# A change to a kernel

A Trainium2 kernel in raw Bass. Each change is traced through the code before it is run; then its result is given, and at the end why.

## The inputs

From the reference program:

~~~python
kernel_name = 'mk_metaformer_d4_conv_nhwc256_r4_afb31f'
~~~

The reference program's inputs, by name, type and shape:

~~~text
x: float32 [16, 16, 16, 64]
L0_conv_w1: float32 [64]
L0_conv_b1: float32 [1]
L0_conv_w2: float32 [64]
L0_conv_b2: float32 [1]
L0_conv_w3: float32 [64]
L0_conv_b3: float32 [1]
L0_ffn_attention_mask: float32 [8, 1, 1, 1024]
L0_ffn_wr: float32 [64, 1]
L0_ffn_br: float32 [1]
L0_ffn_w1: float32 [64, 256]
L0_ffn_b1: float32 [256]
L0_ffn_w2: float32 [256, 64]
L0_ffn_b2: float32 [64]
L1_conv_om_kernel: float32 [3, 3, 64, 27]
L1_conv_om_bias: float32 [27]
L1_conv_kernel: float32 [576, 64]
L1_conv_bias: float32 [64]
L1_ffn_gate_w: float32 [64, 8]
L1_ffn_gate_b: float32 [8]
L1_ffn_W1: float32 [8, 64, 128]
L1_ffn_b1: float32 [8, 128]
L1_ffn_W2: float32 [8, 128, 64]
L1_ffn_b2: float32 [8, 64]
L2_conv_W: float32 [64, 64]
L2_ffn_router_w: float32 [8, 64]
L2_ffn_w1: float32 [8, 64, 64]
L2_ffn_b1: float32 [8, 64]
L2_ffn_w2: float32 [8, 64, 64]
L2_ffn_b2: float32 [8, 64]
L3_conv_w: float32 [64, 64, 3, 3]
L3_conv_b: float32 [64]
L3_conv_u1: complex64 [64, 1, 1, 1]
L3_conv_u2: complex64 [1, 64, 1, 1]
L3_conv_u3: complex64 [1, 1, 3, 1]
L3_ffn_Wr: float32 [64, 8]
L3_ffn_br: float32 [8]
L3_ffn_ln_g: float32 [8, 64]
L3_ffn_ln_b: float32 [8, 64]
L3_ffn_W1: float32 [8, 64, 256]
L3_ffn_b1: float32 [8, 256]
L3_ffn_W2: float32 [8, 256, 64]
L3_ffn_b2: float32 [8, 64]
~~~

## The kernel

This version passes the check below. Parts that the changes do not touch are left out, as marked.

~~~python
from contextlib import ExitStack
import concourse.bass as bass
from concourse import mybir
F32 = mybir.dt.float32
F32R = mybir.dt.float32r
BF16 = mybir.dt.bfloat16
I32 = mybir.dt.int32
ALU = mybir.AluOpType
ACT = mybir.ActivationFunctionType
AX = mybir.AxisListType
P = 128
C = 64
IMG = 16
NT = 4
BLK = NT * P
PIX = IMG * IMG
E = 8
NB = 8
TAPS = 9
KEEP = PIX // 2 - 1
# ... lines 21 to 26 left out
SPLIT0 = {0: 0, 1: 8, 2: 16, 3: 24, 5: 32, 6: 40, 7: 48}
MOE = {3: 8, 5: 4, 7: 16}
CHUNK0 = {1: 0, 3: 16, 5: 80, 7: 112}
MOE0 = {3: 0, 5: 8, 7: 16}
# ... lines 31 to 36 stand in the diff
    if s == 5:
        return [(c,) for c in range(MOE[s])]
    return [(c, c + 1) for c in range(0, MOE[s], 2)]
def weight_of(s, c):
# ... lines 41 to 46 left out
def metaformer(nc, a, out):
    ctx = ExitStack()
    with ctx:
        def sb(name, shape, dt=F32):
            return ctx.enter_context(nc.sbuf_tensor(name, shape, dt))
        def sem(name):
            return ctx.enter_context(nc.semaphore(name))
        banks = ctx.enter_context(nc.psum_tensor("banks", [P, 8, 512], F32))
        bank = [banks[:, i, :] for i in range(8)]
# ... lines 56 to 58 left out
        VT = [sb(f"VT{u}", [C, BLK]) for u in range(2)]
        VS = [sb(f"VS{u}", [P, BLK], F32R) for u in range(2)]
        region = sb("region", [P, 2 * NT * TAPS * C])
        scratch = sb("scratch", [P, 4096])
        def view(t, start, dims):
            size = 1
            for d in dims:
                size *= d
            ap = t[:, start:start + size]
            if len(dims) == 2:
                return ap.rearrange("p (a b) -> p a b", a=dims[0])
            return ap.rearrange("p (a b c) -> p a b c", a=dims[0], b=dims[1])
        VP = [sb(f"VP{u}", [P, 2, IMG + 2, IMG + 2], F32R) for u in range(2)]
        yt = sb("yt", [P, PIX])
# ... lines 73 to 76 left out
        ident = sb("ident", [P, P])
        fold_quads = sb("fold_quads", [2 * QUAD, QUAD])
        identb = sb("identb", [P, P], BF16)
        ones = sb("ones", [P, PIX])
        neghalf = sb("neghalf", [P, NT])
        euler = sb("euler", [P, NT * E])
        prio = sb("prio", [P, NT, E])
        before = sb("before", [P, 2, PIX])
# ... lines 85 to 102 left out
        Ex = view(scratch, 4 * BLK, (NT, PIX))
# ... lines 104 to 108 left out
        junk = sb("junk", [P, PIX])
# ... lines 110 to 112 left out
        wrow = sb("wrow", [P, BLK])
        wcol = sb("wcol", [P, NT])
        above = sb("above", [P, NT])
        tied = sb("tied", [P, NT])
# ... lines 117 to 129 stand in the diff
        hats = sb("hats", [P, 2, NT * TAPS, IMG])
        rest = sb("rest", [P, 2, NT * TAPS, IMG])
        offs = sb("offs", [P, NT, 2 * TAPS])
        HB = [sb(f"HB{u}", [P, NT * TAPS, HAT], BF16) for u in range(2)]
        HT = sb("HT", [HAT, 2, 2, BLK], BF16)
        XR = sb("XR", [P, 3, BLK])
        S = view(scratch, 0, (3, 2, BLK))
# ... lines 137 to 146 stand in the diff
        wgrow = sb("wgrow", [E, C])
        lng = sb("lng", [E, 2, C])
        lngT = sb("lngT", [P, 2, E])
        hid = view(scratch, 0, (4, BLK))
        lg = sb("lg", [P, NT, E])
        ex = sb("ex", [P, NT, E])
        mx = sb("mx", [P, NT])
        sc = sb("sc", [P, NT, E])
        oh1 = sb("oh1", [P, NT, E])
        oh2 = sb("oh2", [P, NT, E])
        l2 = sb("l2", [P, NT, E])
        zz = sb("zz", [P, NT])
        m2 = sb("m2", [P, NT])
        ex2 = sb("ex2", [P, NT])
        cwf = sb("cwf", [P, NT, E])
# ... lines 162 to 168 stand in the diff
        We = sb("We", [P, C])
        VM = [sb(f"VM{u}", [P, PIX]) for u in range(2)]
        ya = sb("ya", [P, PIX])
        ssq = sb("ssq", [P, NT])
        inv2 = [sb(f"inv2{u}", [P, NT]) for u in range(2)]
        relu = [view(region, 2 * BLK * u, (2, BLK)) for u in range(2)]
        sim = [view(region, 2 * BLK * (2 + u), (2, BLK)) for u in range(2)]
        tval = [sb(f"tval{u}", [P, NT, C]) for u in range(2)]
        Ko = sb("Ko", [C, C, TAPS])
        Ki = sb("Ki", [C, TAPS, C])
        Ki_cols = sb("Ki_cols", [P, TAPS, 2, C], F32R)
        c6b = sb("c6b", [P, C])
        ct = sb("ct", [P, BLK])
# ... lines 182 to 207 left out
        w_loaded = sem("w_loaded")
        w2_zeroed = sem("w2_zeroed")
        vec_step = sem("vec_step")
        pool_step = sem("pool_step")
# ... lines 212 to 217 stand in the diff
        v_turned = sem("v_turned")
        vt_ready = sem("vt_ready")
        var2_ready = sem("var2_ready")
        rstd2_ready = sem("rstd2_ready")
# ... lines 222 to 287 left out
        def bcast(ap, n):
            return row(ap).to_broadcast([n, ap.shape[0]])
# ... lines 290 to 296 left out
        loads = [
# ... lines 298 to 302 left out
            (b1[3][:], a["L1_ffn_b1"].rearrange("e h -> h e")),
            (wgrow[:], a["L2_ffn_router_w"]),
            (b1[5][0:C], a["L2_ffn_b1"].rearrange("(n v) h -> v h n", v=2)[0]),
            (b1[5][C:P], a["L2_ffn_b1"].rearrange("(n v) h -> v h n", v=2)[1]),
            (c6b[:], bcast(a["L3_conv_b"], P)),
            (Wg[7][:], a["L3_ffn_Wr"]), (bg[7][:], bcast(a["L3_ffn_br"], P)),
            (lng[:, 0, :], a["L3_ffn_ln_g"]), (lng[:, 1, :], a["L3_ffn_ln_b"]),
            (W2[7][:].rearrange("h (e j) c -> h e j c", j=2), a["L3_ffn_W2"].rearrange("e (j h) c -> h e j c", j=2)),
            (b1[7][:].rearrange("h (e j) -> h e j", j=2), a["L3_ffn_b1"].rearrange("e (j h) -> h e j", j=2)),
# ... lines 312 to 317 left out
        for rows in (slice(0, C), slice(C, P)):
# ... lines 319 to 348 left out
        def _(sp):
# ... lines 350 to 356 left out
            for dst, src in loads:
                sp.dma_start(dst, src).then_inc(w_loaded, 16)
            with sp.Fori(0, NB) as b:
                sp.wait_ge(block_done, b + (7 * NB + 1 + CREDIT))
                sp.dma_start(out_v[:, bass.ds(b * NT, NT), :], X[:, bass.ds(b * NT, NT), :]).then_inc(stored, 16)
            sp.wait_ge(stored, 16 * NB)
        @block.gpsimd
        def _(pool):
            steps = [0]
            def link(ins):
                steps[0] += 1
                ins.then_inc(pool_step, 1)
                pool.wait_ge(pool_step, steps[0])
# ... lines 370 to 408 left out
            pool.nop().then_inc(consts_ready, 1)
# ... lines 410 to 415 left out
            def sum3(out, v):
                part = [v[:, :, j] if len(v.shape) == 3 else v[:, :, :, j] for j in range(3)]
# ... lines 418 to 445 left out
            def seg1(n):
# ... lines 447 to 452 left out
                pool.nop().then_inc(ch_req, 1)
# ... lines 454 to 467 left out
            def seg2(n):
# ... lines 469 to 474 left out
                pool.nop().then_inc(ch_req, 1)
# ... lines 476 to 478 left out
            def inverse(j, norm, scale):
                if scale is None:
                    link(pool.tensor_scalar(factor(11), norm, 1e-12, None, ALU.add))
                else:
                    link(pool.tensor_scalar(factor(11), norm, scale, 1e-12, ALU.mult, ALU.add))
                link(pool.tensor_tensor(factor(j), factor(11), minus1[:], ALU.pow))
            def seg3(n):
# ... lines 486 to 499 left out
                pool.tensor_scalar(Mm[:].rearrange("p r k -> p (r k)"), msum[:, 0:2 * TAPS], factor(10), None, ALU.mult)
                pool.tensor_scalar(vc[:, 0], dc[:, 1, 0], factor(3), None, ALU.mult)
                pool.tensor_scalar(vc[:, 1], dc[:, 1, 1], factor(3), -1.0, ALU.mult, ALU.mult)
                link(pool.tensor_scalar(va[:], au[:], scl[0:C, 9:10], None, ALU.mult))
                pool.nop().then_inc(ch_req, 1)
            def rewind():
                pool.sem_clear(pool_step)
                steps[0] = 0
            pool.wait_ge(first_loaded, 16 * (2 + len(first_loads)))
            link(pool.tensor_scalar(vb[:, 1:2], vb[:, 1:2], -1.0, None, ALU.mult))
            link(pool.tensor_copy(vc[:], ubc[:].rearrange("p h r -> p r h")))
            pool.nop().then_inc(ch_req, 1)
            pool.wait_ge(ch_act, 2)
            link(pool.tensor_copy(Mm[:].rearrange("p r k -> p (r k)"), msum[:, 0:2 * TAPS]))
            rewind()
            def sigma():
# ... lines 516 to 520 left out
                pool.tensor_tensor(invsig[:], factor(0), factor(1), ALU.mult).then_inc(sig_ready, 1)
# ... lines 522 to 536 left out
            def body(i, s, s_next, wrap):
                for u in range(2):
# ... lines 539 to 541 left out
                    if s not in MOE and first_half:
# ... lines 543 to 545 left out
                    if s in MOE and (u == 0 or not wrap):
# ... lines 547 to 551 left out
                    if s in MOE and first_half:
                        seg1(step)
                    if first_half:
                        seg2(step)
                    if s not in (0, 1) and second_half:
                        seg3(step)
                    if second_half:
# ... lines 559 to 564 stand in the diff
                    powers(MOE0[s], s)
                prep(1, s)
# ... lines 567 to 574 stand in the diff
            def copy_turned(dst, ready):
                for h in range(2):
                    ins = act.activation(dst.rearrange("c (m h n) -> c m h n", m=2, h=2)[:, :, h, :],
                                         bank[6][h * C:(h + 1) * C, 0:2 * P].rearrange("c (m n) -> c m n", m=2), ACT.Copy)
# ... lines 579 to 583 left out
            def prep_router(b, s, u):
                act.wait_ge(v_turned, b + (NB * s + 1 + CREDIT))
                if s == 4:
                    act.activation(VM[u][:], bank[6][:, 0:PIX], ACT.Copy).then_inc(vt_ready, 1)
# ... lines 588 to 615 left out
            def gate_stage(i, s, s_next, wrap):
                for u in range(2):
                    b = i * 2 + u
                    act.wait_ge(a_bias, b + 1)
                    for t in range(NT):
                        ins = act.activation(Ex[:, t, :], bank[2 * u][:, (t // 2) * PIX:(t // 2 + 1) * PIX], ACT.Exp,
# ... lines 622 to 630 left out
            def hidden(i, u, s, c, func, bias):
                per = 2 if s == 1 else MOE[s]
# ... lines 633 to 667 left out
            def ht_out(g, slot, taps):
                act.wait_ge(ht_psum, g + 1)
                act.activation(HT[:, slot, 0:taps, :].rearrange("r k n -> r (k n)"),
                               bank[7][0:HAT, 0:taps * BLK // 2].bitcast(BF16), ACT.Copy).then_inc(ht_ready, 1)
# ... lines 672 to 739 left out
            def gelus(i, u, s, unit):
                per = MOE[s]
                for c in unit:
# ... lines 743 to 746 left out
                    act.activation(hid[:, c % 4, :], bank[c % 2][:, :], ACT.Gelu, bias=b1[s][:, w:w + 1]).then_inc(h_ready, 1)
            def cw_out(m):
                act.wait_ge(cw_turned, m + 1)
                act.activation(cwT[:], bank[4][0:2 * E, :], ACT.Copy).then_inc(cwt_ready, 1)
            def wide_out(p, j):
                act.wait_ge(wide_psum, p + 1)
# ... lines 753 to 758 stand in the diff
            def expert_stage(i, s, s_next, wrap):
                units = units_of(s)
                for u in range(2):
                    m = i * 2 + (MOE0[s] + u)
                    p = i * (2 * PAIRS) + (PAIR0[s] + u * PAIRS)
# ... lines 764 to 790 left out
            def attention_stage(i, s, s_next, wrap):
                for u in range(2):
# ... lines 793 to 795 left out
                    act.activation(ya[:], bank[4 + u][:, 0:PIX], ACT.Copy).then_inc(ya_ready, 1)
# ... lines 797 to 814 left out
            for s, stage in enumerate((expert_stage, attention_stage, expert_stage, conv_stage, expert_stage), 3):
                if s in MOE:
# ... lines 817 to 823 left out
        def _(pe):
            pe.sem_inc(v_turned, CREDIT)
            pe.sem_inc(l2_done, 4)
            pe.sem_inc(s_used, 3)
            pe.wait_ge(consts_ready, 2)
            pe.wait_ge(first_loaded, 16 * (2 + len(first_loads)))
# ... lines 830 to 847 stand in the diff
                ins.then_inc(ch_pe, 1)
            def contract(vec):
                m = bank[6][:, 280:280 + 2 * TAPS]
                pe.matmul(m, vec[:, 0:1].to_broadcast([C, P]), U[:, 0:2, :].rearrange("p r k -> p (r k)"),
                          start=True, stop=False)
                pe.matmul(m, vec[:, 1:2].to_broadcast([C, P]), U[:, 1:3, :].rearrange("p r k -> p (r k)"),
# ... lines 854 to 858 left out
            def slot2(n):
# ... lines 860 to 862 left out
                times(lambda k: Ki[:, k, :], vb)
# ... lines 864 to 868 left out
            pe.wait_ge(set_vec, 1)
            pe.wait_ge(ch_req, 1)
            times(lambda k: Ki[:, k, :], vb)
# ... lines 872 to 874 left out
            def turn_v(b, s, u):
# ... lines 876 to 880 left out
                for m in range(2):
                    ins = pe.transpose(bank[6][:, m * P:(m + 1) * P], V[u][:, 2 * m:2 * m + 2, :].rearrange("p t c -> p (t c)"),
                                       ident[:])
                ins.then_inc(v_turned, 1)
            def turn_xn(b, s, u):
                if s == 7:
                    pe.wait_ge(xn_ready, b + 1)
                    pe.wait_ge(vt_ready, b + (NB * s + 1))
                    for m in range(2):
                        ins = pe.transpose(bank[6][:, m * P:(m + 1) * P], XN[:, 2 * m:2 * m + 2, :].rearrange("p t c -> p (t c)"),
                                           ident[:])
# ... lines 892 to 895 left out
            def prep_ahead(part, i, u, s, s_next, wrap):
                if u == 0 and s_next < 8:
                    part(i * 2 + 2 - wrap, s_next, 0)
                elif u == 1 and not wrap:
                    part(i * 2 + 3, s, 1)
            def exact(out, hi, lo, u):
                pe.matmul(out, hi, VS[u][:], start=True, stop=False)
                return pe.matmul(out, lo, VS[u][:], start=False, stop=True)
# ... lines 904 to 927 left out
            def topk_stage(i, s, s_next, wrap):
                for u in range(2):
# ... lines 930 to 933 left out
                    for c in range(2):
                        pe.wait_ge(h_ready, i * 4 + (2 * u + c + 1))
                        exact(bank[c][:, :], W1_hi[1][:, c, :], W1_lo[1][:, c, :], u).then_inc(h_psum, 1)
# ... lines 937 to 951 left out
            def offsets(v):
                om = pair(OFFS_PAIR)[0:2 * QUAD, 0, :]
                for k in range(TAPS):
                    ins = pe.matmul(om, OMK_cols[:, k, :, :].rearrange("p j f -> p (j f)"), window(v, slice(0, 2), k),
# ... lines 956 to 962 left out
            def turn_output(dst):
                for h in range(2):
                    ins = pe.transpose(dst.rearrange("p (m h c) -> p h m c", m=2, h=2)[:, h], yt[:, h * P:(h + 1) * P], ident[:])
                ins.then_inc(y_turned, 1)
            def z_tile(v, t):
                n = TAPS * C // 2
                for h in range(2):
                    for j, kernel in enumerate((KC_hi, KC_lo)):
# ... lines 971 to 984 left out
            def gather(n, k, v):
                pe.wait_ge(s_ready, n + 1 + 3)
                for h in range(2):
                    for m in range(2):
                        ins = pe.matmul(bank[1][m * C:(m + 1) * C, 0:PIX], Z[v][:, 2 * m + h, k * C:(k + 1) * C],
                                        S[:, k % 3, h, m * PIX:(m + 1) * PIX], start=(k == 0 and h == 0),
# ... lines 991 to 996 stand in the diff
                pe.wait_ge(omt_ready, 1)
                turn_offsets()
                pe.wait_ge(emask_ready, 1)
# ... lines 1000 to 1018 left out
            def deform_stage(i, s, s_next, wrap):
                for u in range(2):
# ... lines 1021 to 1115 left out
                    turn_output(bank[1][:, PIX:2 * PIX])
                    if not wrap:
                        turn_offsets()
            def logits(m, s, u):
                for t in range(NT):
                    v = VT[u][:, t * P:(t + 1) * P] if s == 7 else tokens(u, t)
                    ins = pe.matmul(bank[7][:, E * t:E * (t + 1)], v, Wg[s][:], start=True, stop=True)
                ins.then_inc(logits_ready, 1)
            def warm(out, count):
                for _ in range(count):
                    pe.matmul(out, ident[:], before[:].rearrange("p t n -> p (t n)"), start=True, stop=True)
            def first(i, u, s, unit):
                per = MOE[s]
                for c in unit:
# ... lines 1130 to 1132 left out
                    exact(bank[c % 2][:, :], W1_hi[s][:, w, :], W1_lo[s][:, w, :], u % 2).then_inc(h_psum, 1)
            def second(i, u, s, q):
                per, units = MOE[s], units_of(s)
                unit = units[q]
                j = pair_of(s, unit[0])
                p = i * (2 * PAIRS) + (PAIR0[s] + u * PAIRS + j)
# ... lines 1139 to 1149 left out
            def turn_cw(m, p, u):
                pe.wait_ge(cw_ready, m + 1)
                pe.wait_ge(wide_copied, p + 1)
                for t in range(NT):
                    ins = pe.transpose(bank[4][0:2 * E, t * P:(t + 1) * P], cw[u][:, t, :].bitcast(F32), ident[:])
# ... lines 1155 to 1166 left out
                                    start=True, stop=True)
                ins.then_inc(out_psum, 1)
            def expert_start(s):
                if s == 7:
# ... lines 1171 to 1182 stand in the diff
                units = units_of(s)
                for u in range(2):
                    b = i * 2 + u
                    m = b + MOE0[s]
                    p = i * (2 * PAIRS) + (PAIR0[s] + u * PAIRS)
                    more = u == 0 or not wrap
                    for q, unit in enumerate(units):
# ... lines 1190 to 1192 left out
                        if q + 1 < len(units):
                            first(i, u, s, units[q + 1])
# ... lines 1195 to 1212 left out
                    if more:
                        turn_cw(m + 1, p + PAIRS, 1 - u)
                        if s == 7:
                            pe.wait_ge(xt_ready, b + 2)
                        first(i, u + 1, s, units[0])
                    turn_back(b, m, s, u)
            def attention_products(u):
                image = [slice(m * C, (m + 1) * C) for m in range(2)]
                for h in range(2):
                    for m in range(2):
                        ins = pe.matmul(bank[2 * u + m][:, h * PIX:(h + 1) * PIX], VM[u][image[m], h * P:(h + 1) * P],
# ... lines 1224 to 1234 left out
            def attention_stage(i, s, s_next, wrap):
                for u in range(2):
# ... lines 1237 to 1245 left out
                    for j in range(2):
                        for m in range(2):
                            ins = pe.matmul(bank[4 + u][m * C:(m + 1) * C, 0:PIX], tval[u][:, 2 * m + j, :],
                                            sim[u][:, m, j * PIX:(j + 1) * PIX], start=(j == 0), stop=(j == 1),
# ... lines 1250 to 1253 left out
                    for h in range(2):
                        ins = pe.transpose(bank[4 + u][:, PIX + h * P:PIX + (h + 1) * P], ya[:, h * P:(h + 1) * P], ident[:])
                    ins.then_inc(y_ready, 1)
            def convolve(b, u):
                pe.wait_ge(vp_ready, b + (NB + 1))
                pe.wait_ge(yt_ready, b + (NB - 1))
                for k in range(TAPS):
                    ins = pe.matmul(bank[4 + u][:, :], Ki_cols[:, k, :, :].rearrange("p j o -> p (j o)"),
                                    window(u, slice(0, 2), k), start=(k == 0), stop=(k == TAPS - 1))
# ... lines 1263 to 1266 left out
            def conv_stage(i, s, s_next, wrap):
                for u in range(2):
# ... lines 1269 to 1273 left out
                    pe.matmul(bank[2 + u][:, PIX:PIX + 1], ones[0:C, 0:P], ones[0:C, 0:1], start=True, stop=True)
# ... lines 1275 to 1280 left out
            for s, stage in enumerate((gate_stage, topk_stage, deform_stage, expert_stage, attention_stage,
# ... lines 1282 to 1286 left out
                elif s in MOE:
                    expert_start(s)
                elif s == 0:
                    gate_start(s)
                elif s == 4:
                    attention_start(s)
                elif s == 6:
# ... lines 1294 to 1300 stand in the diff
        def _(vec):
            steps = [0]
            def mark(ins):
                steps[0] += 1
                ins.then_inc(vec_step, 1)
            def settle():
                vec.wait_ge(vec_step, steps[0])
            def link(ins):
                mark(ins)
                settle()
            def rewind():
                if steps[0]:
                    settle()
                vec.sem_clear(vec_step)
                steps[0] = 0
# ... lines 1316 to 1322 left out
            for j, k in enumerate((0, 2, 3)):
                w = gcol[:, k:k + 1].to_broadcast([P, P])
                link(vec.tensor_copy(rep_hi[:, j, :], w))
                mark(vec.tensor_tensor(rep_lo[:, j, :], w, rep_hi[:, j, :].bitcast(F32), ALU.subtract))
            mark(vec.tensor_tensor(fold[:], ident[:, 0:C], ident[:, C:P], ALU.add))
            one_of = [ident[0:2 * E, v * E:(v + 1) * E].rearrange("r (e o) -> r e o", o=1).to_broadcast([2 * E, E, C])
                      for v in range(2)]
            mark(vec.tensor_tensor(select[:].rearrange("r j (v c) -> r (j v) c", v=2), one_of[0], one_of[1], ALU.add))
            mark(vec.tensor_tensor(fold_quads[:], ident[0:2 * QUAD, 0:QUAD], ident[0:2 * QUAD, QUAD:2 * QUAD], ALU.add))
# ... lines 1332 to 1337 left out
            mark(vec.tensor_copy(Ki[:, 0:8, :].rearrange("i k o -> i (k o)"), bank[0][0:C, :]))
            mark(vec.tensor_copy(Ki[:, 8, :], bank[1][0:C, 0:C]))
            settle()
            vec.nop().then_inc(set_vec, 1)
# ... lines 1342 to 1377 stand in the diff
                settle()
                for t in range(NT):
                    mark(vec.bn_aggr(moments[:, t, :], stats[:, t, :]))
                settle()
                vec.tensor_scalar(vareps[:], moments[:, :, 1], eps, None, ALU.add).then_inc(ready, 1)
            def prep_stats(b, s):
                if s == 0 and not isinstance(b, int):
                    vec.wait_ge(x_loaded, 16 * (NB - 2))
                stats_of(lambda t: X[:, bass.ds(b * NT + t, 1), :].rearrange("p o c -> p (o c)"), EPS_OF[s], var_ready)
            def prep_norm(b, s, u):
                vec.wait_ge(rstd_ready, b + (NB * s + 1))
                vec.wait_ge(v_turned, b + (NB * s + 1))
                for t in range(NT):
                    place = 2 * (t % 2) + t // 2 if s == 4 else t
                    ins = vec.tensor_scalar(V[u][:, place, :], X[:, bass.ds(b * NT + t, 1), :].rearrange("p o c -> p (o c)"),
                                            moments[:, t, 0:1], rstd[:, t:t + 1], ALU.subtract, ALU.mult)
                ins.then_inc(v_ready, 1)
                if s == 7:
# ... lines 1396 to 1400 left out
                    for t in range(NT):
                        ins = vec.tensor_scalar(XN[:, t, :], V[u][:, t, :], moments[:, t, 0:1], rstd[:, t:t + 1],
                                                ALU.subtract, ALU.mult)
                    ins.then_inc(xn_ready, 1)
            def prep_split(b, s, u):
                if s in SPLIT0:
                    vec.wait_ge(hi_ready, b + (SPLIT0[s] + 1))
                    for h in range(2):
                        part = [VS[u][j * C:(j + 1) * C].rearrange("c (m h n) -> c m h n", m=2, h=2)[:, :, h, :] for j in range(2)]
                        v = bank[6][h * C:(h + 1) * C, 0:2 * P].rearrange("c (m n) -> c m n", m=2)
                        ins = vec.tensor_tensor(part[1], v, part[0].bitcast(F32), ALU.subtract)
                    ins.then_inc(xt_ready if s == 7 else vt_ready, 1)
            def ahead(part, i, u, s, s_next, wrap):
# ... lines 1414 to 1419 left out
                if part is prep_stats:
                    part(b, s2)
                else:
                    part(b, s2, u)
            def xblock(b):
                return X[:, bass.ds(b * NT, NT), :]
            def gate_stage(i, s, s_next, wrap):
                for u in range(2):
                    b = i * 2 + u
                    rows = bank[2 * u][:, :].rearrange("p (m n) -> p m n", m=2)
                    vec.wait_ge(a_rows, b + 1)
                    mark(vec.tensor_reduce(rowmax[:], rows, AX.X, ALU.max))
                    mark(vec.tensor_reduce(rowmin[:], rows, AX.X, ALU.min))
                    mark(vec.tensor_scalar(x1[:], bank[4 + u][:, 0:NT], gbias[:, 1:2], None, ALU.add))
                    settle()
                    mark(vec.tensor_scalar(hi1[:], rowmax[:], gbias[:, 0:1], None, ALU.add))
                    mark(vec.tensor_scalar(lo1[:], rowmin[:], gbias[:, 0:1], None, ALU.add))
                    mark(vec.tensor_scalar(xb1[:], x1[:], gbias[:, 0:1], None, ALU.mult))
                    settle()
                    for m in range(2):
                        mark(vec.tensor_scalar(phi[:, 2 * m:2 * m + 2], x1[:, 2 * m:2 * m + 2], hi1[:, m:m + 1], None, ALU.mult))
                        mark(vec.tensor_scalar(plo[:, 2 * m:2 * m + 2], x1[:, 2 * m:2 * m + 2], lo1[:, m:m + 1], None, ALU.mult))
                    settle()
                    link(vec.tensor_tensor(phi[:], phi[:], plo[:], ALU.max))
                    vec.tensor_tensor(ebias[:], xb1[:], phi[:], ALU.subtract).then_inc(a_bias, 1)
                    ahead(prep_stats, i, u, s, s_next, wrap)
                    vec.wait_ge(a_exp, b + 1)
                    for t in range(NT):
                        m = t // 2
                        mark(vec.scalar_tensor_tensor(junk[:], bank[2 * u + 1][:, m * PIX:(m + 1) * PIX], gbias[:, 2:3],
                                                      Ex[:, t, :], ALU.add, ALU.mult, accum_out=num[:, t:t + 1]))
                        settle()
                    link(vec.reciprocal(den[:], den[:]))
                    vec.tensor_tensor(feats[:], num[:], den[:], ALU.mult).then_inc(a_feat, 1)
# ... lines 1454 to 1456 left out
                    for t in range(NT):
                        xt = X[:, bass.ds(b * NT + t, 1), :].rearrange("p o c -> p (o c)")
                        ins = vec.scalar_tensor_tensor(xt, V[u][:, t, :], gate[:, t:t + 1], xt, ALU.mult, ALU.add)
# ... lines 1460 to 1463 left out
                    rewind()
            def topk_stage(i, s, s_next, wrap):
                for u in range(2):
# ... lines 1467 to 1469 left out
                    for t in range(NT):
                        mark(vec.scalar_tensor_tensor(Ex[:, t, 0:P], wrow[:, t * P:(t + 1) * P], 1.0, ident[:],
                                                      ALU.mult, ALU.mult, accum_out=wcol[:, t:t + 1]))
# ... lines 1473 to 1496 left out
            def hats_distances(b):
# ... lines 1498 to 1504 left out
                vec.nop().then_inc(dist_ready, 1)
                link(vec.tensor_scalar(mask[:], emask[:], 1.0, 0.5, ALU.add, ALU.mult))
                mark(vec.reciprocal(mask[:], mask[:]))
            def hats_masked(b):
# ... lines 1509 to 1513 left out
                vec.nop().then_inc(hat_ready, 1)
            def hats_rest(g, v):
# ... lines 1516 to 1520 left out
                vec.nop().then_inc(hat_ready, 1)
# ... lines 1522 to 1527 left out
            def products(n, k, p):
# ... lines 1529 to 1532 left out
                vec.tensor_tensor(S[:, k % 3], pair(p), xr, ALU.mult).then_inc(s_ready, 1)
            def deform_start(s):
# ... lines 1535 to 1542 left out
                rewind()
            def deform_stage(i, s, s_next, wrap):
                for u in range(2):
# ... lines 1546 to 1576 left out
                    vec.tensor_scalar(yt[:], bank[1][:, 0:PIX], kcb[:], None, ALU.add).then_inc(yt_ready, 1)
                    vec.wait_ge(y_turned, b + 1)
                    vec.tensor_tensor(xblock(b), xblock(b), bank[1][:, PIX:2 * PIX].rearrange("p (t c) -> p t c", t=NT),
                                      ALU.add).then_inc(block_done, 1)
                    rewind()
                    vec.wait_ge(block_done, b + (NB * s + 1 + CREDIT))
            def wide(ap):
                return ap.rearrange("p (t o) -> p t o", o=1).to_broadcast([P, NT, E])
            def choose(m, s):
                vec.wait_ge(logits_ready, m + 1)
                raw = bank[7][:, 0:NT * E].rearrange("p (t e) -> p t e", t=NT)
                if s != 5:
                    link(vec.tensor_tensor(sc[:], raw, bg[s][:].rearrange("p (o e) -> p o e", o=1).to_broadcast([P, NT, E]),
                                           ALU.add))
                    raw = sc[:]
                link(vec.tensor_reduce(mx[:], raw, AX.X, ALU.max))
                link(vec.tensor_tensor(lg[:], raw, wide(mx[:]), ALU.subtract))
                if s == 3:
                    vec.nop().then_inc(lg_ready, 1)
                link(vec.scalar_tensor_tensor(sc[:], lg[:], 0.0, prio[:], ALU.is_equal, ALU.mult))
                link(vec.tensor_reduce(mx[:], sc[:], AX.X, ALU.max))
                link(vec.tensor_tensor(oh1[:], sc[:], wide(mx[:]), ALU.is_equal))
                link(vec.scalar_tensor_tensor(l2[:], oh1[:], -1e30, lg[:], ALU.mult, ALU.add))
                link(vec.tensor_reduce(m2[:], l2[:], AX.X, ALU.max))
                if s != 3:
                    vec.nop().then_inc(lg_ready, 1)
                link(vec.tensor_tensor(oh2[:], l2[:], wide(m2[:]), ALU.is_equal))
                link(vec.tensor_tensor(sc[:], oh2[:], prio[:], ALU.mult))
                link(vec.tensor_reduce(mx[:], sc[:], AX.X, ALU.max))
                link(vec.tensor_tensor(oh2[:], sc[:], wide(mx[:]), ALU.is_equal))
            def weigh(m, s, u):
                vec.wait_ge(ex_ready, m + 1)
                if s == 3:
# ... lines 1610 to 1612 left out
                    link(vec.tensor_tensor(oh1[:], oh1[:], ex[:], ALU.mult))
                else:
                    mark(vec.tensor_scalar(zz[:], ex2[:], 1.0, None, ALU.add))
                    link(vec.tensor_tensor(oh2[:], oh2[:], wide(ex2[:]), ALU.mult))
                    mark(vec.reciprocal(zz[:], zz[:]))
                    link(vec.tensor_tensor(oh1[:], oh1[:], oh2[:], ALU.add))
                link(vec.tensor_tensor(cwf[:], oh1[:], wide(zz[:]), ALU.mult))
                link(vec.tensor_copy(cw[u][:, :, 0:E], cwf[:]))
                vec.tensor_tensor(cw[u][:, :, E:2 * E], cwf[:], cw[u][:, :, 0:E].bitcast(F32), ALU.subtract).then_inc(cw_ready, 1)
            def weight(i, j, s, u):
                per = MOE[s]
                last = max(c for c in range(per) if pair_of(s, c) == j)
                p = i * (2 * PAIRS) + (PAIR0[s] + u * PAIRS + j)
                vec.wait_ge(l2_done, i * (2 * per) + (CHUNK0[s] + u * per + last + 1 + 4))
                vec.wait_ge(wide_copied, p + 2)
                vec.scalar_tensor_tensor(weighted[:] if j else summed[u][:], bank[2 + j % 2][:, :], b2[s][:, j:j + 1],
                                         cwide[:, j, :], ALU.add, ALU.mult).then_inc(pair_used, 1)
                if j:
                    vec.wait_ge(pair_used, p + (PAIR_CREDIT + 1))
                    add = vec.tensor_tensor(summed[u][:], summed[u][:], weighted[:], ALU.add)
                    if j < PAIRS - 1:
                        link(add)
                    else:
# ... lines 1636 to 1645 stand in the diff
                    b = i * 2 + u
                    m = b + MOE0[s]
                    more = u == 0 or not wrap
                    ahead(prep_stats, i, u, s, s_next, wrap)
# ... lines 1650 to 1664 left out
                    rewind()
                    vec.wait_ge(block_done, b + (NB * s + 1 + CREDIT))
            def attention_values(b, u):
                link(vec.tensor_tensor(tmp[:], V[u][:], V[u][:], ALU.mult))
# ... lines 1669 to 1672 left out
                for m in range(2):
                    inv = inv2[u][:].rearrange("p (h m o) -> p h m o", m=2, o=1)[:, :, m].to_broadcast([P, 2, C])
                    ins = vec.tensor_tensor(tval[u][:, 2 * m:2 * m + 2, :],
                                            bank[7 if m == 0 else 6][:, 256:256 + P].rearrange("p (t c) -> p t c", t=2), inv, ALU.mult)
                ins.then_inc(tval_ready, 1)
            def scale_of(u):
                return inv2[u][:].rearrange("p (t o) -> p t o", o=1).to_broadcast([P, NT, C])
            def attention_stage(i, s, s_next, wrap):
                for u in range(2):
# ... lines 1682 to 1687 left out
                    turned = bank[4 + u][:, PIX:2 * PIX].rearrange("p (h m c) -> p h m c", h=2, m=2)
                    link(vec.tensor_tensor(tmp[:].rearrange("p (m h) c -> p h m c", m=2), turned,
                                           inv2[u][:].rearrange("p (h m o) -> p h m o", m=2, o=1).to_broadcast([P, 2, 2, C]), ALU.mult))
                    vec.tensor_tensor(xblock(b), xblock(b), tmp[:], ALU.add).then_inc(block_done, 1)
                    ahead(prep_split, i, u, s, s_next, wrap)
                    rewind()
                    vec.wait_ge(block_done, b + (NB * s + 1 + CREDIT))
            def conv_stage(i, s, s_next, wrap):
                for u in range(2):
# ... lines 1697 to 1700 left out
                    link(vec.tensor_tensor(tmp[:], xblock(b), c6b[:].rearrange("p (o c) -> p o c", o=1).to_broadcast([P, NT, C]),
# ... lines 1702 to 1704 left out
                    vec.scalar_tensor_tensor(xblock(b), bank[2 + u][:, 0:PIX].rearrange("p (t c) -> p t c", t=NT),
                                             invsig[:, 0:1], tmp[:], ALU.mult, ALU.add).then_inc(block_done, 1)
                    ahead(prep_norm, i, u, s, s_next, wrap)
                    ahead(prep_split, i, u, s, s_next, wrap)
                    rewind()
# ... lines 1710 to 1713 left out
            rewind()
            for s, stage in enumerate((gate_stage, topk_stage, deform_stage, expert_stage, attention_stage,
# ... lines 1716 to 1718 left out
                elif s in MOE:
                    expert_start(s)
                else:
                    if s == 1:
                        later_weights()
# ... lines 1724 to 1728 left out
                    rewind()
# ... lines 1730 to 1732 left out
def kernel(**inputs):
# ... lines 1734 to 1739 left out
    for name, value in inputs.items():
# ... lines 1741 to 1752 left out
~~~

## The check

Each version is built for the chip and then run in the instruction-level simulator with its race detector on. The run must end, and the outputs must be finite and agree with the reference within bounds. A version can fail by a data race, a semaphore race, a deadlock, NaN or inf, wrong values, a read of memory that it has not written, or a refusal by the build. The simulator fills memory that was never written with NaN and refuses most reads of bytes that still belong to an earlier tile. The race detector takes semaphore waits and drains, with what follows from them, as order. Queue order serves between TensorE's matmuls and transposes, except in the row-tile case below; on another engine it does not order a compute instruction's write after an earlier compute instruction's read, whatever the distance. It also counts as data races, when nothing orders them, two engines on one PSUM bank and 32-partition quadrant, reads included; two matmuls from different row tiles of one tiling mode into one bank and quadrant; and two Pool instructions in which different Q7 cores both read or both write the same 16 partitions, the cores being counted from each operand's start partition. A wait on an engine's compute instruction covers its earlier compute instructions. Most reads of SBUF or PSUM bytes last written under another tensor's name are refused, padding included.

## Change 1, to the kernel above

~~~diff
--- before.py
+++ after.py
@@ -31,6 +31,8 @@
 PAIRS = E // 2
 PAIR0 = {3: 0, 5: 32, 7: 64}
 STEP0 = {0: 0, 1: 4, 2: 8, 5: 16}
+W1_SLICES = {1: 2, 3: E, 5: E // 2, 7: 2 * E}
+SPLITS = {2: 2, 3: 16, 7: 20}
 CREDIT = 2
 PAIR_CREDIT = 4
 def units_of(s):
@@ -117,13 +119,14 @@
         coef = sb("coef", [P, NT])
         XV = sb("XV", [P, NT, C])
         tmp = sb("tmp", [P, NT, C])
-        OMK = view(scratch, 0, (TAPS, 3 * TAPS))
+        cwide_rows = sb("cwide", [P, PAIRS * BLK])
+        OMK = view(cwide_rows, 1536, (TAPS, 3 * TAPS))
         OMK_cols = sb("OMK_cols", [P, TAPS, 2, QUAD], F32R)
         omb = sb("omb", [2 * QUAD, 1])
         omt = sb("omt", [2 * QUAD, BLK])
-        KC = view(scratch, 256, (TAPS, C))
         KC_hi = sb("KC_hi", [P, TAPS * C], F32R)
         KC_lo = sb("KC_lo", [P, TAPS * C], F32R)
+        KC = sb("KC", [P, TAPS, C])
         kcb = sb("kcb", [P, 1])
         emask = sb("emask", [P, NT, TAPS])
         mask = sb("mask", [P, NT, TAPS])
@@ -137,10 +140,10 @@
         Z = [view(region, u * NT * TAPS * C, (NT, TAPS * C)) for u in range(2)]
         Wg = {3: sb("Wg3", [P, E]), 5: sb("Wg5", [P, E]), 7: sb("Wg7", [C, E])}
         bg = {3: sb("bg3", [P, E]), 7: sb("bg7", [P, E])}
-        W1 = {1: view(region, 0, (2, P)), 3: view(region, 256, (E, P)), 5: view(region, 1280, (E // 2, P)),
-              7: view(region, 1792, (2 * E, P))}
-        W1_hi = {s: sb(f"W1_hi{s}", [P, W1[s].shape[1], P], F32R) for s in W1}
-        W1_lo = {s: sb(f"W1_lo{s}", [P, W1[s].shape[1], P], F32R) for s in W1}
+        W1_hi = {s: sb(f"W1_hi{s}", [P, n, P], F32R) for s, n in W1_SLICES.items()}
+        W1_lo = {s: sb(f"W1_lo{s}", [P, n, P], F32R) for s, n in W1_SLICES.items()}
+        W1 = {1: view(region, 0, (2, P)), 3: view(cwide_rows, 0, (E, P)), 5: view(cwide_rows, 1024, (E // 2, P)),
+              7: sb("W1_7", [P, 2 * E, P])[:]}
         W2 = {3: sb("W2_3", [P, E, C]), 5: sb("W2_5", [P, E // 2, 2 * C]), 7: sb("W2_7", [P, 2 * E, C])}
         b1 = {3: sb("b1_3", [P, E]), 5: sb("b1_5", [P, E // 2]), 7: sb("b1_7", [P, 2 * E])}
         b2 = {3: sb("b2_3", [P, PAIRS]), 5: sb("b2_5", [P, PAIRS]), 7: sb("b2_7", [P, PAIRS])}
@@ -162,7 +165,7 @@
         cw = [sb(f"cw{u}", [P, NT, 2 * E], F32R) for u in range(2)]
         cwT = sb("cwT", [2 * E, BLK], F32R)
         select = sb("select", [2 * E, PAIRS, P], F32R)
-        cwide = sb("cwide", [P, PAIRS, BLK])
+        cwide = cwide_rows[:].rearrange("p (j n) -> p j n", j=PAIRS)
         weighted = sb("weighted", [P, BLK])
         summed = [sb(f"summed{u}", [P, BLK]) for u in range(2)]
         fold = sb("fold", [P, C])
@@ -212,6 +215,7 @@
         consts_ready = sem("consts_ready")
         set_pe = sem("set_pe")
         set_vec = sem("set_vec")
+        split_ready = sem("split_ready")
         var_ready = sem("var_ready")
         rstd_ready = sem("rstd_ready")
         v_ready = sem("v_ready")
@@ -559,6 +563,29 @@
                         if not (s == 5 and wrap):
                             front()
                         rewind()
+                    if u == 0 and s in (2, 6):
+                        split_later(i, s, wrap)
+            def split(hi, raw, lo, first=None):
+                link(pool.tensor_copy(hi, raw))
+                pool.tensor_tensor(lo, raw, (first or hi).bitcast(F32), ALU.subtract).then_inc(split_ready, 1)
+            def split_later(i, s, wrap):
+                if s == 2:
+                    part = bass.ds(i * 2, 2)
+                    split(W1_hi[3][:, part, :], W1[3][:, part, :], W1_lo[3][:, part, :])
+                    part = bass.ds(i, 1)
+                    split(W1_hi[5][:, part, :], W1[5][:, part, :], W1_lo[5][:, part, :])
+                    if not wrap:
+                        part = bass.ds(i * 3, 3)
+                        for rows in (slice(0, C), slice(C, P)):
+                            split(Ki_cols[rows, part, 0, :], Ki[:, part, :], Ki_cols[rows, part, 1, :], Ki_cols[0:C, part, 0, :])
+                if s == 6:
+                    pool.wait_ge(set_vec, 4)
+                    w = W1[7][:, bass.ds(i * 4, 4), :].rearrange("p (e j) h -> p e (j h)", j=2)
+                    g = lngT[:, 0, bass.ds(i * 2, 2)].rearrange("p (e o) -> p e o", o=1).to_broadcast([P, 2, 2 * P])
+                    link(pool.tensor_tensor(w, w, g, ALU.mult))
+                    part = bass.ds(i * 4, 4)
+                    split(W1_hi[7][:, part, :], W1[7][:, part, :], W1_lo[7][:, part, :])
+                rewind()
             prep(0, 0)
             for s in range(8):
                 if s in MOE:
@@ -567,8 +594,14 @@
                 if s == 0:
                     front()
                     rewind()
+                if s == 1:
+                    pool.wait_ge(w_loaded, 16 * len(loads))
+                    split(KC_hi[:], KC[:].rearrange("p k f -> p (k f)"), KC_lo[:])
+                    split(OMK_cols[:, :, 0, 0:3 * TAPS], OMK, OMK_cols[:, :, 1, 0:3 * TAPS])
+                    rewind()
                 if s == 6:
                     sigma()
+                    rewind()
                 trips(pool, s, body)
         @block.scalar
         def _(act):
@@ -753,6 +786,8 @@
                 act.wait_ge(pair_used, p + 1)
                 act.activation(cwide[:, j, :], bank[4][:, :], ACT.Copy).then_inc(wide_copied, 1)
             def expert_start(s):
+                if s == 7:
+                    act.wait_ge(set_vec, 4)
                 gelus(0, 0, s, units_of(s)[0])
                 cw_out(MOE0[s])
                 prep(1, s, 1)
@@ -830,18 +865,19 @@
             for k in range(TAPS):
                 ins = pe.transpose(bank[k // 8][0:C, (k % 8) * C:(k % 8 + 1) * C], Ko[:, :, k], ident[0:C, 0:C])
             ins.then_inc(set_pe, 1)
-            def later_weights():
-                pe.wait_ge(w_loaded, 16 * len(loads))
-                pe.transpose(bank[2][0:C, 0:E], wgrow[:], ident[0:E, 0:E])
+            def turned_weights():
+                pe.transpose(bank[5][0:C, 0:E], wgrow[:], ident[0:E, 0:E])
                 for j in range(2):
-                    ins = pe.transpose(bank[2][0:C, E * (j + 1):E * (j + 2)], lng[:, j, :], ident[0:E, 0:E])
+                    ins = pe.transpose(bank[5][0:C, E * (j + 1):E * (j + 2)], lng[:, j, :], ident[0:E, 0:E])
                 ins.then_inc(set_pe, 1)
-                pe.wait_ge(set_vec, 2)
+            def last_bias():
+                pe.wait_ge(set_vec, 3)
                 for c in range(MOE[7]):
-                    ins = pe.matmul(bank[3][:, c:c + 1], W1[7][0:C, c, :], lngT[0:C, 1, c // 2:c // 2 + 1],
+                    ins = pe.matmul(bank[5][:, PIX + c:PIX + c + 1], W1[7][0:C, c, :], lngT[0:C, 1, c // 2:c // 2 + 1],
                                     start=True, stop=True)
+                    if c % 4 == 3:
+                        warm(bank[4], 1)
                 ins.then_inc(set_pe, 1)
-                pe.wait_ge(set_vec, 3)
             def times(weights, vec):
                 for k in range(TAPS):
                     ins = pe.matmul(bank[6][0:C, 256 + 2 * k:258 + 2 * k], weights(k), vec[:], start=True, stop=True)
@@ -991,6 +1027,7 @@
                                         stop=(k == TAPS - 1 and h == 1), skip_group_check=True)
                 ins.then_inc(s_used, 1)
             def deform_start(s):
+                pe.wait_ge(split_ready, SPLITS[s])
                 pe.wait_ge(vp_ready, 1)
                 offsets(0)
                 z_tile(0, 0)
@@ -1171,12 +1208,18 @@
                     pe.wait_ge(xt_ready, 1)
                 else:
                     pe.wait_ge(vt_ready, NB * s + 1)
+                if s != 5:
+                    pe.wait_ge(split_ready, SPLITS[s])
                 first(0, 0, s, units_of(s)[0])
                 pe.wait_ge(vt_ready, NB * s + 1)
                 logits(MOE0[s], s, 0)
+                if s == 3:
+                    turned_weights()
                 warm(bank[4], 2)
                 pe.wait_ge(lg_ready, MOE0[s] + 1)
-                warm(bank[4], 6 if s == 3 else 2)
+                if s == 3:
+                    last_bias()
+                warm(bank[4], 2)
                 turn_cw(MOE0[s], PAIR0[s], 0)
                 prep(1, s, 1)
             def expert_stage(i, s, s_next, wrap):
@@ -1294,7 +1337,7 @@
                     conv_start(s)
                 else:
                     if s == 1:
-                        later_weights()
+                        pe.wait_ge(set_vec, 2)
                     prep(1, s, 1)
                 trips(pe, s, stage)
         @block.vector
@@ -1342,36 +1385,19 @@
             rewind()
             def later_weights():
                 vec.wait_ge(w_loaded, 16 * len(loads))
-                for s in (1, 3, 5):
-                    mark(vec.tensor_copy(W1_hi[s][:], W1[s]))
-                for rows in (slice(0, C), slice(C, P)):
-                    mark(vec.tensor_copy(Ki_cols[rows, :, 0, :], Ki[:]))
-                mark(vec.tensor_copy(OMK_cols[:, :, 0, 0:3 * TAPS], OMK))
-                mark(vec.tensor_copy(KC_hi[:], KC.rearrange("p k f -> p (k f)")))
-                settle()
-                for s in (1, 3, 5):
-                    mark(vec.tensor_tensor(W1_lo[s][:], W1[s], W1_hi[s][:].bitcast(F32), ALU.subtract))
-                for rows in (slice(0, C), slice(C, P)):
-                    mark(vec.tensor_tensor(Ki_cols[rows, :, 1, :], Ki[:], Ki_cols[0:C, :, 0, :].bitcast(F32), ALU.subtract))
-                mark(vec.tensor_tensor(OMK_cols[:, :, 1, 0:3 * TAPS], OMK, OMK_cols[:, :, 0, 0:3 * TAPS].bitcast(F32),
-                                       ALU.subtract))
-                mark(vec.tensor_tensor(KC_lo[:], KC.rearrange("p k f -> p (k f)"), KC_hi[:].bitcast(F32), ALU.subtract))
+                link(vec.tensor_copy(W1_hi[1][:], W1[1]))
+                vec.tensor_tensor(W1_lo[1][:], W1[1], W1_hi[1][:].bitcast(F32), ALU.subtract).then_inc(set_vec, 1)
+                rewind()
+            def turned_weights():
                 vec.wait_ge(set_pe, 2)
                 for rows in (slice(0, C), slice(C, P)):
-                    mark(vec.tensor_copy(Wg[5][rows], bank[2][0:C, 0:E]))
-                    mark(vec.tensor_copy(lngT[rows], bank[2][0:C, E:3 * E].rearrange("c (j e) -> c j e", j=2)))
+                    mark(vec.tensor_copy(Wg[5][rows], bank[5][0:C, 0:E]))
+                    mark(vec.tensor_copy(lngT[rows], bank[5][0:C, E:3 * E].rearrange("c (j e) -> c j e", j=2)))
                 settle()
                 vec.nop().then_inc(set_vec, 1)
+            def last_bias():
                 vec.wait_ge(set_pe, 3)
-                mark(vec.tensor_tensor(b1[7][:], b1[7][:], bank[3][:, 0:MOE[7]], ALU.add))
-                for e in range(E):
-                    w = W1[7][:, 2 * e:2 * e + 2, :]
-                    mark(vec.tensor_scalar(w, w, lngT[:, 0, e:e + 1], None, ALU.mult))
-                settle()
-                link(vec.tensor_copy(W1_hi[7][:], W1[7]))
-                link(vec.tensor_tensor(W1_lo[7][:], W1[7], W1_hi[7][:].bitcast(F32), ALU.subtract))
-                vec.nop().then_inc(set_vec, 1)
-                rewind()
+                vec.tensor_tensor(b1[7][:], b1[7][:], bank[5][:, PIX:PIX + MOE[7]], ALU.add).then_inc(set_vec, 1)
             def stats_of(src, eps, ready):
                 for t in range(NT):
                     mark(vec.bn_stats(stats[:, t, :], src(t)))
@@ -1636,10 +1662,14 @@
                         add.then_inc(sum_ready, 1)
             def expert_start(s):
                 choose(MOE0[s], s)
+                if s == 3:
+                    turned_weights()
                 prep_stats(1, s)
                 weigh(MOE0[s], s, 0)
                 prep_norm(1, s, 1)
                 prep_split(1, s, 1)
+                if s == 3:
+                    last_bias()
                 rewind()
             def expert_stage(i, s, s_next, wrap):
                 for u in range(2):
~~~

### Trace

**Step 1. The diff, hunk by hunk.**
1. Adds `W1_SLICES` and `SPLITS = {2: 2, 3: 16, 7: 20}`.
2. `cwide_rows` [P, 2048] takes the name "cwide"; OMK becomes a view at 1536; KC becomes its own tensor.
3. W1[3] and W1[5] become views of `cwide_rows` at 0 and 1024; W1[7] becomes tensor "W1_7".
4. `cwide` becomes a view of `cwide_rows`.
5. New semaphore `split_ready`.
6. Pool gains `split` and `split_later` in `body`, at u == 0 of s = 2 and s = 6.
7. Pool at s = 1 splits KC and OMK; a `rewind()` follows `sigma()`.
8. ACT waits `set_vec` 4 at s = 7.
9. PE: `later_weights` becomes `turned_weights` and `last_bias`, on bank 5.
10. PE waits on `split_ready` at the starts of s = 2, 3 and 7.
11. PE runs both pieces in `expert_start(3)`, and waits `set_vec` 2 at s = 1.
12. Vector keeps only the W1[1] split early; the other two pieces go to `expert_start(3)`.

**Step 2. Do the `split_ready` counts meet SPLITS?**
Before the s = 1 trips come two splits, so 2. At s = 2 each trip gives one for W1[3] and one for W1[5], with two more for Ki if `not wrap`. Eight blocks at two per trip make four trips: 4·2 + 3·2 = 14, total 16. At s = 6 there are four more, total 20. All three constants agree. Slices: W1[3] is covered by 0–1, 2–3, 4–5, 6–7; W1[5] by 0 to 3; Ki by taps 0–2, 3–5, 6–8; W1[7] by four groups of four. Nothing is left unwritten.

**Step 3. Does cwide overwrite raw weights too early?**
The views span 0–1024, 1024–1536 and 1536–1779 of 2048 elements, disjoint and in bounds. ACT writes `cwide[:, j, :]` in `wide_out` after PE's `wide_psum`. PE executes `pe.wait_ge(split_ready, SPLITS[s])` with 16 before `first` at s = 3. The sixteenth increment is W1[5]'s last subtract, and a wait on it covers earlier Pool reads. That line closes the aliasing. The tensor name is the same, so the name rule is not met.

**Step 4. Do waits lost with `later_weights` matter?**
PE no longer waits on `w_loaded`. Vector does, then increments `set_vec` to 2 on the W1_lo[1] subtract, and PE waits for 2 at s = 1. Reads of `wgrow`, `lng` and W1[7] at s = 3 are therefore behind the loads. Pool waits on `w_loaded` itself.

**Step 5. Is there a cycle at `expert_start(3)`?**
PE issues `first`, `logits`, the three transposes (`set_pe` 2), then waits `lg_ready`. Vector raises `lg_ready` inside `choose` before `turned_weights`, where it waits `set_pe` 2. Then `set_vec` reaches 3 and PE's `last_bias` proceeds to `set_pe` 3. Vector runs `prep_stats`, `weigh`, `prep_norm`, `prep_split`, then waits `set_pe` 3. PE's `turn_cw` waits `cw_ready`, given by `weigh`, which comes before Vector's `last_bias`. No cycle in the printed lines.

**Step 6. Bank 5.**
Vector's copies settle before `set_vec` 3, and PE writes columns from PIX only after `pe.wait_ge(set_vec, 3)`. Vector's read of those columns follows `set_pe` 3. The interleaved `warm(bank[4], 1)` writes another bank. Each bias column is one start-and-stop matmul; the Trainium skill says that `first_mm` clears bits and not data, so earlier columns survive. Other users of bank 5 in `expert_stage` are left out.

**Step 7. W1[7] scaling on Pool.**
`pool.wait_ge(set_vec, 4)` comes after Vector's `last_bias`, itself after PE's reads of W1[7]. The multiply is linked, the copy is linked, and the subtract raises `split_ready`. `w` is [P, 2, 256] and `g` broadcasts to the same shape. PE waits for 20 before using W1_hi[7]. The order holds.

**Step 8. Pool step counter.**
`split` uses `link` only for the copy, so `pool_step` holds no outstanding increment when `rewind()` clears it. The subtract is not in that count, which leaves it unwaited on Pool.

**Step 9. Can the unwaited subtract meet the Q7-core rule?**
In most splits all operands start at partition 0, so partition 16k belongs to core k. The Ki split differs: `for rows in (slice(0, C), slice(C, P))`. For rows 64–127 the output starts at 64, so cores 0–3 write partitions 64–127, while a full-width instruction has cores 4–7 write them.

Take trip i = 0, s = 2, u = 0. W1_lo[5]'s subtract is full width. The copy to `Ki_cols[0:64]` is linked, and its wait covers that subtract. The subtract for rows 0–63 writes with cores 0–3 on 0–63. The copy to rows 64–127 reads Ki on 0–63 with cores 0–3 and writes 64–127 with cores 0–3; its unwaited predecessor shares no partition under another core. It is linked. So the beginning is ordered.

The end is `pool.tensor_tensor(lo, ...).then_inc(split_ready, 1)` with lo = `Ki_cols[64:128, 0:3, 1, :]`: cores 0–3 write 64–127, and `rewind()` follows, a clear and not a wait.

**Step 10. What does Pool do next?**
It goes to u = 1 of the same trip. `seg3(step)` runs for s = 2 in the second half of a step. It writes `factor(11)` and `factor(j)` through `inverse`; these sit in `scl`, of which `scl[0:C, 9:10]` is only a part, and `invsig[:]`, read as a [P, 1] scalar, is the product of two of them. `Mm` is scaled from `msum`, which comes from a matmul broadcast to [C, P]. These are 128-partition writes, with cores 4–7 on 64–127.

Does a wait between cover the subtract? PE is the only reader of `split_ready`, with thresholds 2, 16 and 20; no engine waits for the values reached in the middle trips. A reply to a `ch_req` request issued before the split does not cover the subtract. The Trainium skill warns that consecutive Pool instructions are no barrier between Q7 cores. If the first u = 1 instruction were linked and 64 partitions wide, its wait would cover the subtract; the lines that would show it are left out.

**Step 11. Remaining places.**
SBUF grows by 8 KiB for W1_7 and 2.25 KiB for KC; the total cannot be formed. In `OMK_cols` the split writes only columns 0–26, as before. `first or hi` relies on AP truthiness, which nothing printed restricts. The removed Vector subtract also used `Ki_cols[0:C]` as its hi operand, so values match.

**Step 12. Weighing.**
Counts, aliasing, waits and bank 5 close. The open place is the last Ki subtract of trips 0 to 2 at s = 2: cores 0–3 write partitions 64–127 with nothing on Pool waiting for it, before full-width Pool writes by cores 4–7. The forecast is a data race, first met in the first s = 2 trip, with doubt left by the hidden lines that open u = 1.

Verdict before the run: it fails with a data race (chance of passing: 38 in 100).

### Result

The version passed the check. It also gave the right result on a Trainium2 chip.

## Why change 1 passed

A near version deadlocked:

~~~text
DeadlockException: Deadlock detected!
simulate(): machine quiescent with 11 timeline(s) still parked — deadlock:
  Core 0: PL waits for an instruction of its own.
  The program has branches, so an instruction said to be still to come may never run.
  Core 0: PL is stuck at I-1729 (RegisterAlu, just before kernel.py:569): pool_step (Sem105) is 1 and must be >= 13. PL I-1713 (TensorTensor, kernel.py:585) adds 1 on each pass of its loop, and PL is stuck in that loop at I-1729; 3 more instructions would add to it.
[cut]
~~~

From that version to this one:

~~~diff
--- before.py
+++ after.py
@@ -564,5 +564,5 @@
                             front()
                         rewind()
-                    if u == 0:
+                    if u == 0 and s in (2, 6):
                         split_later(i, s, wrap)
             def split(hi, raw, lo, first=None):
@@ -602,4 +602,5 @@
                 if s == 6:
                     sigma()
+                    rewind()
                 trips(pool, s, body)
         @block.scalar
~~~

The easiest place to break was Pool's step count on entry to the s = 6 loop. `link` adds one to the Python number `steps[0]` and builds `pool.wait_ge(pool_step, steps[0])` with that constant. A loop body is built once and run several times, so a body that has linked instructions before it clears the semaphore must be built from zero. That rule comes from the code.

`split_later` ends with `rewind()`, which clears `pool_step` each pass. The line that keeps the body right is the `rewind()` directly after `sigma()`. With it, the linked multiply waits for 1, the linked copy for 2, and the next pass starts again at 0.

The near version lacked it, and its message fits. The guard `s in (2, 6)` differs too, but `split_later` is called at s = 6 in both versions. `pool_step` is 1 and must reach 13. I-1713, a TensorTensor, is the multiply `pool.tensor_tensor(w, w, g, ALU.mult)`, and its own increment gave the 1. Thirteen is that increment plus 12 left from `sigma()`, a number inferred because part of `sigma` is left out. The first pass likely got through on the carried count; after the clear, a later pass could reach only 1.

The `split_ready` totals 2, 16 and 20 also hold. The chip run of the passing version gave the right result; no chip run of the near version is shown.

The trace in hindsight. Steps 10 and 12 went wrong. They had from step 9, which holds, a genuine rule and a genuine unlinked subtract into `Ki_cols[64:128, 0:3, 1, :]`, but no printed conflicting pair. Step 10 took `factor(11)` and `factor(j)` as 128-partition writes and as following with no wait between. The width has support, since `invsig` is used as a per-partition scalar over all the partitions of `X`, but the missing wait has none: `def inverse` prints a helper and not the first instruction after the split. Its own condition, that a linked 64-partition instruction would cover the subtract, left the race undecided. The simulator reported none; that settles nothing about the chip, and the printed lines do not show what orders the pair.

Step 8 missed the deciding place. Step 1 listed "a `rewind()` follows `sigma()`", yet step 8 checked only that `split` leaves nothing pending before the clear. It never asked what value `steps[0]` has when the s = 6 body is built. `link`, the clear in `rewind` and the linked multiply in `split_later` would have shown that the entry count must be zero. The recounts in step 2 stand.

To carry over. When a change puts counted waits and a semaphore clear inside a loop body that is built once, check that the Python count is zero when the body is built, including what any linked code just before the loop leaves in it.
